# A change to a kernel

A Trainium2 kernel in raw Bass. Each change is traced through the code before it is run; then its result is given, and at the end why.

## The inputs

From the reference program:

~~~python
kernel_name = 'mk_audio_tower_d1_tok_aud1d512_r4_f5ffe8'
~~~

The reference program's inputs, by name, type and shape:

~~~text
x: float32 [64, 4000]
L0_attn_W_in: float32 [644, 128]
L0_attn_conv_w: float32 [384, 1, 4]
L0_attn_conv_b: float32 [384]
L0_attn_dt_bias: float32 [4]
L0_attn_A_log: float32 [4]
L0_attn_D: float32 [4]
L0_attn_norm_w: float32 [256]
L0_attn_W_out: float32 [128, 256]
L0_ffn_gate_w: float32 [128, 16]
L0_ffn_w1: float32 [16, 128, 512]
L0_ffn_b1: float32 [16, 512]
L0_ffn_w2: float32 [16, 512, 128]
L0_ffn_b2: float32 [16, 128]
L0_ffn_sw1: float32 [128, 512]
L0_ffn_sb1: float32 [512]
L0_ffn_sw2: float32 [512, 128]
L0_ffn_sb2: float32 [128]
~~~

## The kernel

This version passes the check below. Parts that the changes do not touch are left out, as marked.

~~~python
from contextlib import ExitStack
import numpy as np
import concourse.bass as bass
from concourse import mybir
F32 = mybir.dt.float32
F16 = mybir.dt.float16
BF16 = mybir.dt.bfloat16
I32 = mybir.dt.int32
U32 = mybir.dt.uint32
ALU = mybir.AluOpType
ACT = mybir.ActivationFunctionType
AX = mybir.AxisListType
B, S = 64, 33
HOP = 128
NBLK = S + 1
TOK = 3 * S
T = -(-B // 3)
PAIRS = T // 2
BANKS = -(-T // 4)
PAIR = 2 * TOK
NTOK = B * S
D, DIN, NST, NH, HD = 128, 256, 64, 4, 64
E, HID, HC = 16, 512, 4
CAP = NTOK // E
EPS = 1e-5
MAIN = 128
LEFT = CAP - MAIN
NL = E * LEFT
SLOTB = 16
SLOTA = -(-CAP // SLOTB)
ROW = D + E
GROUPS = 3
BIG = 4096.0
VALUE0 = T * TOK // 2
XCUT = ((0, 2), (2, 6), (6, 12), (12, 17), (17, 22))
AHEAD = 8
NORM1 = ((0, 8), (8, 16), (16, T))
NORM2 = ((0, 14), (14, 18), (18, T))
DIGITS = 15
QUARTER = E // 4
def program(nc, a):
    ctx = ExitStack()
    with ctx:
        def sb(name, shape, dt=F32):
            return ctx.enter_context(nc.sbuf_tensor(name, shape, dt))
        def sem(name):
            return ctx.enter_context(nc.semaphore(name))
        xT = sb("xT", [128, 2, T * TOK])
        wtok = sb("wtok", [128, 2 * D])
        w_in = sb("w_in", [128, 644])
        w_out_raw = sb("w_out_raw", [128, 2, D])
        d_eye = sb("d_eye", [TOK, NH, TOK])
        w_out = sb("w_out", [128, 2, D])
        cols = sb("cols", [128, 17])
        norm_w, conv_w, conv_b = cols[:, 0:2], cols[:, 2:14], cols[:, 14:17]
# ... lines 56 to 73 left out
        def const(n):
            nonlocal at
            at += n
            return consts[:, at - n:at]
# ... lines 78 to 92 left out
        uT = sb("uT", [128, T * TOK])
        o = sb("o", [TOK, T, D + 1])
        table = sb("table", [TOK, T, ROW])
        stats = sb("stats", [TOK, T, 6])
        small = sb("small", [TOK, 8, T])
        mean, rstd, s_sum, s_dif, s_sq, s_var, shift = (small[:, n, :] for n in range(7))
        zero = sb("zero", [128, D])
        half_neg = sb("half_neg", [TOK, T])
        share = sb("share", [128, 1])
        eps16 = sb("eps16", [TOK, 2])
        dtw = sb("dtw", [TOK, 9, T * NH])
        dt_x, dt_abs, dt_exp, dt_log, dt, decay, bias_s, dt_c, ln_dt = (dtw[:, n, :] for n in range(9))
        rms = sb("rms", [TOK, 2, T])
        exp_a = sb("exp_a", [TOK, NH])
        decay_p = sb("decay_p", [TOK, 2, NH])
        work = sb("work", [128, 7300])
        used = [0]
        def carve(p, *shape):
            n = int(np.prod(shape))
            used[0] += n
            assert used[0] <= 7300
            ap = work[0:p, used[0] - n:used[0]]
            names = "abcd"[:len(shape)]
            if len(shape) == 1:
                return ap
            return ap.rearrange(f"p ({' '.join(names)}) -> p {' '.join(names)}", **dict(zip(names[1:], shape[1:])))
        conv = carve(128, 3, PAIR)
        tanh3 = carve(128, 2, PAIR)
        tanhz = carve(128, 2, PAIR)
        xs = carve(128, 2, PAIR)
        bs = carve(NST, PAIR)
        cs = carve(NST, PAIR)
        tanhb = carve(128, PAIR)
        zs = carve(128, 2, PAIR)
        xrow = carve(TOK, 2, DIN)
        lmask = carve(TOK, 2, NH, TOK)
        gm = carve(TOK, 2, NH, TOK)
        yg = carve(128, 2, PAIR)
        ysq = carve(128, 2, PAIR)
        ysum = carve(128, PAIR)
        yg_last = carve(128, 2, PAIR)
        ysum_last = carve(128, PAIR)
        used[0] = 0
        got = carve(128, E + 1, ROW)
        ys = carve(128, 4, D)
        yl = carve(NL, 2, D)
        hid = carve(128, 2, HC, PAIR)
        stage = carve(TOK, 2, 2, D)
        xe = xT[:, 0, 0:E * CAP].rearrange("p (e c) -> p e c", e=E)
        ye = uT[:, 0:E * CAP].rearrange("p (e c) -> p e c", e=E)
        mx = sb("mx", [TOK, T])
        den = sb("den", [TOK, T])
# ... lines 145 to 190 left out
        ps = ctx.enter_context(nc.psum_tensor("ps", [128, 8, 512], F32))
# ... lines 192 to 196 left out
        h_mm, h_sb, st_a = sem("h_mm"), sem("h_sb"), sem("st_a")
        var_ok, pow_ok, u_ok, uT_mm, uT_sb = sem("var_ok"), sem("pow_ok"), sem("u_ok"), sem("uT_mm"), sem("uT_sb")
        dt_mm, dtx_ok, log_ok, dec_ok, cum_mm, cum_ok = (sem(n) for n in (
            "dt_mm", "dtx_ok", "log_ok", "dec_ok", "cum_mm", "cum_ok"))
        v_step, a_step, p_step = sem("v_step"), sem("a_step"), sem("p_step")
        ua_ok, u2a_ok, shift_ok = sem("ua_ok"), sem("u2a_ok"), sem("shift_ok")
        prep_v, prep_p, exp_a_ok = sem("prep_v"), sem("prep_p"), sem("exp_a_ok")
        x_mm, bc_mm, z_mm, y_mm, seg_mm, xtr_mm, g_mm, o_mm = (sem(n) for n in (
            "x_mm", "bc_mm", "z_mm", "y_mm", "seg_mm", "xtr_mm", "g_mm", "o_mm"))
        raw_ok, taps, tanh_b, tanh_z, tanh_x, exp_ok, xrow_ok, o_sb = (sem(n) for n in (
            "raw_ok", "taps", "tanh_b", "tanh_z", "tanh_x", "exp_ok", "xrow_ok", "o_sb"))
        bc_ok, yd_ok, yg_ok, xs_ok, zs_ok, gm_ok, dec_p, ysq_ok = (sem(n) for n in (
            "bc_ok", "yd_ok", "yg_ok", "xs_ok", "zs_ok", "gm_ok", "dec_p", "ysq_ok"))
        tap_v, tap0_ok, sq_p, ms_ok, rms_ok, skip_ok, dtc_ok, ln_ok = (sem(n) for n in (
            "tap_v", "tap0_ok", "sq_p", "ms_ok", "rms_ok", "skip_ok", "dtc_ok", "ln_ok"))
        h2_ok, st2_ok, u2_ok, u2T_mm, u2T_sb, hb_ok = (sem(n) for n in (
            "h2_ok", "st2_ok", "u2_ok", "u2T_mm", "u2T_sb", "hb_ok"))
        lg_mm, sm_v, sm_a, prob_ok, pT_mm, pT_sb, tab_st = (sem(n) for n in (
            "lg_mm", "sm_v", "sm_a", "prob_ok", "pT_mm", "pT_sb", "tab_st"))
        cmp_ok, cnt_mm, srch_v, l1_mm, hid_ok, l2_mm, stg_ok, out_st = (sem(n) for n in (
            "cmp_ok", "cnt_mm", "srch_v", "l1_mm", "hid_ok", "l2_mm", "stg_ok", "out_st"))
        out_st = [sem("out_st0"), sem("out_st1")]
        tot_ok, off_mm, pos_ok, posT_mm, hot_ok, lst_mm, lst_ok, lst_st = (sem(n) for n in (
            "tot_ok", "off_mm", "pos_ok", "posT_mm", "hot_ok", "lst_mm", "lst_ok", "lst_st"))
        zero_ok, odd_st = sem("zero_ok"), sem("odd_st")
        added, joined = [sem("added0"), sem("added1")], sem("joined")
        hot_a = sem("hot_a")
        dg_ok, idx_mm, idx_ok = sem("dg_ok"), sem("idx_mm"), sem("idx_ok")
        got_ld = [sem(f"got_ld{n}") for n in range(E + 1)]
# ... lines 226 to 228 left out
        table_dram = nc.dram_tensor("table_dram", (T * TOK, ROW), F32).ap()
        out = a["out"]
        odd_dram = nc.dram_tensor("odd_dram", (NTOK, D), F32).ap()
        block = ctx.enter_context(nc.Block())
        def tile_of(ap, t, n=1):
            return ap[:, bass.ds(t * TOK, n * TOK)]
        def pair(i):
            return not isinstance(i, int) or 0 <= i < PAIRS
        def last(i):
            return isinstance(i, int) and i == PAIRS - 1
        def ps_h(t, n=1):
            return psf[0:TOK, bass.ds(t * 128, n * 128)]
        XA, XB, BC = ps[:, 0, 0:PAIR], ps[:, 0, PAIR:2 * PAIR], ps[:, 1, 0:PAIR]
        Z = ps[:, 2, 0:2 * PAIR]
        SEG = [ps[0:TOK, 3 + j, 0:NH * TOK] for j in range(2)]
        G = [ps[0:TOK, 3 + j, NH * TOK:(NH + 1) * TOK] for j in range(2)]
        Y = ps[:, 5, 0:2 * PAIR].rearrange("p (c n) -> p c n", c=2)
        XR = ps[0:TOK, 6, :].rearrange("p (j c) -> p j c", j=2)
        O = ps[0:TOK, 7, 0:2 * (D + 1)].rearrange("p (j c) -> p j c", j=2)
        @block.sync
        def _(sp):
            for dst, name, key in (
                    (wtok[:, :], "wtok", "wtok"), *((xT[:, :, c * TOK:n * TOK], c, n) for c, n in XCUT), (w_in[:, :], "w_in", "w_in"),
                    (ident[:, :], "ident", "ident"), (rows[:, :], "rows", "rows"), (tri[:, :], "tri", "tri"),
                    (mask32[:, :], "mask", "mask"), (cols[:, :], "cols", "cols"),
                    (w_out_raw[:, :, :], "w_out", "w_out"), (gate_w[:, :], "gate_w", "gate"),
                    (consts[:, :], "consts", "consts"), (sw1[:, :], "sw1", "sw1"), (sw2[:, :, :], "sw2", "sw2"),
                    (sb2[:, :], "sb2", "sb2"), (biases[:, :], "biases", "biases"),
                    (w1[:, :, :], "w1", "w1"), (w2[:, :, :], "w2", "w2")):
                if isinstance(name, int):
                    sp.dma_start(dst, a["xT"][:, :, name * TOK:key * TOK]).then_inc(x_ld[name], 16)
                    continue
                sp.dma_start(dst, a[name]).then_inc(ld[key], 16)
            sp.wait_ge(zero_ok, 1)
            sp.dma_start(odd_dram.rearrange("(p r) c -> p r c", r=B // 2),
                         zero[0:NTOK // (B // 2), :].unsqueeze(1).broadcast_to([NTOK // (B // 2), B // 2, D])).then_inc(odd_st, 16)
            sp.wait_ge(prob_ok, 2)
            sp.dma_start(table_dram.rearrange("(t p) c -> p t c", p=TOK), table[:, :, :]).then_inc(tab_st, 16)
            with sp.Fori(0, PAIRS // 2) as i:
                for q in range(2):
                    sp.wait_ge(stg_ok, 2 * i + q + 1)
                    sp.dma_start(out[bass.ds((2 * i + q) * PAIR, PAIR), :].rearrange("(j p) c -> p j c", p=TOK),
                                 stage[:, q, :, :]).then_inc(out_st[q], 16)
            sp.wait_ge(stg_ok, PAIRS)
            sp.dma_start(out[(PAIRS - 1) * PAIR:NTOK - S, :], stage[:, 0, 0, :]).then_inc(out_st[0], 16)
            sp.dma_start(out[NTOK - S:NTOK, :], stage[0:S, 0, 1, :]).then_inc(out_st[0], 16)
        @block.tensor
        def _(pe):
            def project(p):
                if pair(p) and pair(p - 1):
                    pe.wait_ge(taps, 3 * p)
                if pair(p):
                    for dst, c in ((XA, 256), (XB, 384)):
                        mm = pe.matmul(dst, w_in[:, c:c + 128], tile_of(uT, 2 * p, 2), start=True, stop=True)
                    mm.then_inc(x_mm, 1)
                    pe.matmul(BC, w_in[:, 512:640], tile_of(uT, 2 * p, 2), start=True, stop=True).then_inc(bc_mm, 1)
            def block_mm(i):
                if pair(i):
                    if pair(i - 1):
                        pe.wait_ge(gm_ok, i)
                    pe.wait_ge(dec_p, i + 1)
                    for j in range(2):
                        for hh in range(NH):
                            pe.matmul(SEG[j][:, hh * TOK:(hh + 1) * TOK],
                                      decay_p[:, j, hh:hh + 1].broadcast_to([TOK, TOK]), tri[:, :],
                                      start=(hh == 0), stop=False, skip_group_check=True)
                        mm = pe.matmul(SEG[j], ident16[0:TOK, 0:TOK],
                                       mask[:, :].unsqueeze(1).broadcast_to([TOK, NH, TOK]),
                                       start=False, stop=True, skip_group_check=True)
                    mm.then_inc(seg_mm, 1)
                    pe.wait_ge(bc_ok, i + 1)
                    for j in range(2):
                        mm = pe.matmul(G[j], bs[:, j * TOK:(j + 1) * TOK], cs[:, j * TOK:(j + 1) * TOK],
                                       start=True, stop=True)
                    mm.then_inc(g_mm, 1)
                if pair(i - 1):
                    pe.wait_ge(skip_ok, i)
                    pe.wait_ge(xrow_ok, i)
                    if pair(i - 2):
                        pe.wait_ge(yg_ok, i - 1)
                    for j in range(2):
                        for hh in range(NH):
                            mm = pe.matmul(Y[64 * (hh % 2):64 * (hh % 2) + 64, hh // 2, j * TOK:(j + 1) * TOK],
                                           xrow[:, j, hh * HD:(hh + 1) * HD], gm[:, j, hh, :], start=True, stop=True)
                    mm.then_inc(y_mm, 1)
                if pair(i):
                    pe.wait_ge(xs_ok, i + 1)
                    for j in range(2):
                        for c in range(2):
                            mm = pe.transpose(XR[:, j, c * 128:(c + 1) * 128], xs[:, c, j * TOK:(j + 1) * TOK],
                                              ident[:, :])
                    mm.then_inc(xtr_mm, 1)
                    if pair(i - 1):
                        pe.wait_ge(zs_ok, i)
                    for c in range(2):
                        mm = pe.matmul(Z[:, c * PAIR:(c + 1) * PAIR], w_in[:, c * 128:(c + 1) * 128],
                                       tile_of(uT, 2 * i, 2), start=True, stop=True)
                    mm.then_inc(z_mm, 1)
                if pair(i - 2):
                    yg_, ysum_ = (yg_last, ysum_last) if last(i - 2) else (yg, ysum)
                    pe.wait_ge(yg_ok, i - 1)
                    pe.wait_ge(ysq_ok, i - 1)
                    if pair(i - 3):
                        pe.wait_ge(o_sb, i - 2)
                    for j in range(2):
                        for c in range(2):
                            pe.matmul(O[:, j, 0:D], yg_[:, c, j * TOK:(j + 1) * TOK], w_out[:, c, :],
                                      start=(c == 0), stop=(c == 1))
                        mm = pe.matmul(O[:, j, D:D + 1], ysum_[:, j * TOK:(j + 1) * TOK], share[:, :],
                                       start=True, stop=True)
                    mm.then_inc(o_mm, 1)
            pe.wait_ge(ld["wtok"], 16)
            for t in range(T):
                if t in x_ld:
                    pe.wait_ge(x_ld[t], 16)
                for half in range(2):
# ... lines 345 to 347 left out
            pe.wait_ge(ld["ident"], 16)
            def turn_tiles(t0, t1, src, even, odd, turned, alone=0):
                for t in range(t0, t1):
                    if t < alone:
                        pe.wait_ge(even, t + 1)
                    elif t % 2:
                        pe.wait_ge(odd, (t - alone) // 2 + 1)
                    else:
                        pe.wait_ge(even, alone + (t - alone) // 2 + 1)
                    pe.transpose(psf[:, t * 128:t * 128 + TOK], src[:, t, 0:D], ident[0:TOK, 0:TOK]).then_inc(turned, 1)
            for k, (t0, t1) in enumerate(NORM1):
                pe.wait_ge(h_sb, -(-t1 // 4))
                turn_tiles(t0, t1, u, u_ok, ua_ok, uT_mm)
                if k == 0:
                    pe.wait_ge(ld["w_in"], 16)
                    pe.wait_ge(uT_sb, 2)
                    project(0)
# ... lines 365 to 371 left out
            pe.wait_ge(dec_ok, 1)
            pe.matmul(ps[0:TOK, 7, 0:T * NH], tri[:, :], decay, start=True, stop=True).then_inc(cum_mm, 1)
            pe.wait_ge(prep_v, 3)
            block_mm(0)
# ... lines 376 to 384 left out
            def l1(p):
                for c in range(HC):
                    mm = pe.matmul(ps[:, 2 * (p % 2) + c // 2, (c % 2) * PAIR:(c % 2 + 1) * PAIR],
                                   sw1[:, c * 128:(c + 1) * 128], tile_of(uT, 2 * p, 2), start=True, stop=True)
                mm.then_inc(l1_mm, 1)
            def l2(p):
                pe.wait_ge(hid_ok, p + 1)
                if p >= 2:
                    pe.wait_ge(stg_ok, p - 1)
                for j in range(2):
                    for c in range(HC):
                        mm = pe.matmul(ps[0:TOK, 4 + p % 2, j * D:(j + 1) * D], hid[:, p % 2, c, j * TOK:(j + 1) * TOK],
                                       sw2[:, c, :], start=(c == 0), stop=(c == HC - 1))
                mm.then_inc(l2_mm, 1)
            pe.wait_ge(ld["gate"], 16)
            pe.wait_ge(zs_ok, PAIRS)
            pe.wait_ge(yg_ok, PAIRS)
            turn_tiles(*NORM2[0], table, u2_ok, u2a_ok, u2T_mm, NORM2[0][1])
            for t in range(T):
# ... lines 404 to 421 left out
            for m in range(DIGITS):
                pe.wait_ge(cmp_ok, m + 1)
                pe.matmul(ps[:, 7, 0:3], same16[:, :], cnt[:, :], start=True, stop=True).then_inc(cnt_mm, 1)
                if m % 2:
                    l1(m // 2 + 2)
# ... lines 427 to 430 left out
            pe.matmul(ps[:, 7, 0:6], same_e, pre[:, :], start=True, stop=False)
            pe.matmul(ps[:, 7, 0:6], below, tot[:, :], start=False, stop=True).then_inc(off_mm, 1)
            l2(8)
            pe.wait_ge(pos_ok, 1)
# ... lines 435 to 449 left out
            pe.matmul(ps[0:NL, 7, 32:32 + NL], sel16[0:QUARTER * SLOTA, :], dgl[:, :], start=True, stop=True)
            pe.matmul(ps[0:NL, 7, 16:17], dgl[:, :], sel16[0:QUARTER * SLOTA, 0:1], start=True, stop=True).then_inc(idx_mm, 1)
            for b in range(SLOTB):
                mm = pe.matmul(ps[:, 6, 256:256 + E], slide16[0:QUARTER * SLOTA, SLOTB - b:SLOTB - b + MAIN],
# ... lines 454 to 461 left out
            def first(e):
                pe.wait_ge(got_ld[e], 16)
                if e:
                    pe.wait_ge(xe_sb, e)
                pe.transpose(ps[:, 6 + e % 2, 128 + 0:256], got[:, e, 0:D], ident[:, :]).then_inc(xe_mm, 1)
            def layer1(e):
                pe.wait_ge(xe_sb, e + 2)
                if e >= 2:
                    pe.wait_ge(e1_ok, e - 1)
                b = 2 * (e % 2)
                for c in range(HC):
                    mm = pe.matmul(ps[:, b + c // 2, (c % 2) * CAP:(c % 2 + 1) * CAP], w1[:, e, c * 128:(c + 1) * 128],
                                   xe[:, e, :], start=True, stop=True)
                mm.then_inc(e1_mm, 1)
            def layer2(e):
                pe.wait_ge(e1_ok, e + 1)
                if e >= 2:
                    pe.wait_ge(ys_ok, e - 1)
                for c in range(HC):
                    mm = pe.matmul(ps[:, 4 + e % 2, 0:CAP], w2[:, e, c * D:(c + 1) * D], hid[:, e % 2, c, 0:CAP],
                                   start=(c == 0), stop=(c == HC - 1))
                mm.then_inc(e2_mm, 1)
            def turn(e):
                pe.wait_ge(ye_ok, e + 1)
                if e >= 2:
                    pe.wait_ge(ys_ok, e - 1)
                pe.transpose(ps[:, 4 + e % 2, 256:384], ye[:, e, 0:MAIN], ident[:, :]).then_inc(yt_mm, 1)
# ... lines 489 to 500 left out
            pe.wait_ge(yel_ok, 1)
            pe.transpose(ps[0:NL, 6, 0:D], yel[:, :], ident[:, :]).then_inc(yt_mm, 1)
            pe.wait_ge(left_ok, 1)
            pe.matmul(ps[0:NL, 6, 256:256 + D], eqm[:, :], yl[:, 0, :], start=True, stop=True).then_inc(left_mm, 1)
        @block.scalar
        def _(act):
            def last_tap(p):
                if pair(p):
                    act.wait_ge(x_mm, p + 1)
                    if pair(p - 1):
                        act.wait_ge(xs_ok, p)
                    for c in range(2):
                        tp = act.activation(conv[:, c, :], ps[:, 0, c * PAIR:(c + 1) * PAIR], ACT.Identity,
                                            scale=conv_w[:, 4 * c + 3:4 * c + 4], bias=conv_b[:, c:c + 1])
                    tp.then_inc(tap0_ok, 1)
                    act.wait_ge(bc_mm, p + 1)
                    act.activation(conv[:, 2, :], BC, ACT.Identity, scale=conv_w[:, 11:12], bias=conv_b[:, 2:3])\
                       .then_inc(tap0_ok, 1)
            def half_tanh(p):
                if pair(p):
                    act.wait_ge(taps, 3 * p + 3)
                    act.activation(tanhb[:, :], conv[:, 2, :], ACT.Tanh, scale=0.5).then_inc(tanh_b, 1)
                    act.activation(tanh3[:, 0:2, :], conv[:, 0:2, :], ACT.Tanh, scale=0.5).then_inc(tanh_x, 1)
            def block_act(i):
                if pair(i):
                    act.wait_ge(g_mm, i + 1)
                    for j in range(2):
                        for hh in range(NH):
                            ex_ = act.activation(lmask[:, j, hh, :], SEG[j][:, hh * TOK:(hh + 1) * TOK], ACT.Exp,
                                                 bias=bias_s[:, bass.ds((2 * i + j) * NH + hh, 1)])
                    ex_.then_inc(exp_ok, 1)
                    act.wait_ge(xtr_mm, i + 1)
                    if pair(i - 1):
                        act.wait_ge(y_mm, i)
                    act.activation(xrow[:, :, :], XR, ACT.Copy).then_inc(xrow_ok, 1)
                    act.wait_ge(z_mm, i + 1)
                    act.activation(tanhz[:, :, :].rearrange("p c n -> p (c n)"), Z, ACT.Tanh, scale=0.5).then_inc(tanh_z, 1)
                half_tanh(i + 1)
                if pair(i - 2):
                    act.wait_ge(o_mm, i - 1)
                    act.activation(o[:, bass.ds(2 * (i - 2), 2), :], O, ACT.Copy).then_inc(o_sb, 1)
            act.wait_ge(p_step, 1)
            act.activation(tanhz[0:TOK, 0, 0:T], half_neg[:, :], ACT.Exp).then_inc(a_step, 1)
            def keep_h(g):
                n = min(4, T - 4 * g)
                act.wait_ge(h_mm, 4 * g + n)
                act.activation(h[:, 4 * g:4 * g + n, :].rearrange("p t c -> p (t c)"), ps_h(4 * g, n), ACT.Copy)\
                   .then_inc(h_sb, 1)
            def normalise(t0, t1, src, dst, ok):
                for t in range(t0 + 1, t1, 2):
                    act.activation(dst[:, t, 0:D], src[:, t, :], ACT.Identity, scale=rstd[:, t:t + 1],
                                   bias=shift[:, t:t + 1]).then_inc(ok, 1)
            def keep_turned(g, turned, kept):
                n = min(4, T - 4 * g)
                act.wait_ge(turned, 4 * g + n)
                act.activation(tile_of(uT, 4 * g, n).rearrange("p (t c) -> p t c", t=n),
                               psf[:, g * 512:g * 512 + n * 128].rearrange("p (t c) -> p t c", t=n)[:, :, 0:TOK],
                               ACT.Copy).then_inc(kept, 1)
            for g in range(4):
                keep_h(g)
# ... lines 561 to 563 left out
                keep_h(g)
            for g in range(2):
                keep_turned(g, uT_mm, uT_sb)
            act.wait_ge(shift_ok, 2)
            normalise(*NORM1[1], h, u, ua_ok)
            act.wait_ge(ld["cols"], 16)
            last_tap(0)
            for g in range(2, 4):
                keep_turned(g, uT_mm, uT_sb)
            act.wait_ge(shift_ok, 3)
            normalise(*NORM1[2], h, u, ua_ok)
            for g in range(4, BANKS):
                keep_turned(g, uT_mm, uT_sb)
# ... lines 577 to 579 left out
            act.wait_ge(dtx_ok, 1)
            act.activation(dt_abs, dt_x, ACT.Abs).then_inc(a_step, 1)
            act.wait_ge(a_step, 2)
            act.activation(dt_exp, dt_abs, ACT.Exp, scale=-1.0).then_inc(a_step, 1)
            act.wait_ge(a_step, 3)
            act.activation(dt_log, dt_exp, ACT.Ln, bias=1.0).then_inc(log_ok, 1)
            last_tap(1)
            act.wait_ge(dtc_ok, 1)
            act.activation(ln_dt, dt_c, ACT.Ln).then_inc(ln_ok, 1)
            act.activation(tanhz[:, 0, 0:1], ident[:, 0:1], ACT.Tanh).then_inc(a_step, 1)
            act.wait_ge(a_step, 4)
            act.wait_ge(cum_ok, 1)
            block_act(0)
            for i in range(1, 3):
                last_tap(i + 1)
                block_act(i)
            with act.Fori(3, PAIRS - 1) as i:
                last_tap(i + 1)
                block_act(i)
            block_act(PAIRS - 1)
            block_act(PAIRS)
            block_act(PAIRS + 1)
            for k, (t0, t1) in enumerate(NORM2):
                if k:
                    act.wait_ge(shift_ok, 3 + k)
                    normalise(t0, t1, h, table, u2a_ok)
                for g in range(t0 // 4, BANKS if t1 == T else t1 // 4):
                    keep_turned(g, u2T_mm, u2T_sb)
            act.wait_ge(sm_v, 1)
            act.activation(ex[:, :, :], prob[:, 0:T, :], ACT.Exp).then_inc(sm_a, 1)
            act.wait_ge(ld["biases"], 16)
            def gelu(p, q):
                act.wait_ge(l1_mm, p + 1)
                for c in range(HC):
                    g_ = act.activation(hid[:, q, c, :], ps[:, 2 * q + c // 2, (c % 2) * PAIR:(c % 2 + 1) * PAIR],
                                        ACT.Gelu_apprx_tanh, bias=sb1[:, c:c + 1])
                g_.then_inc(hid_ok, 1)
# ... lines 617 to 633 left out
        def _(pool):
            pool.memset(half_neg[:, :], -0.5).then_inc(p_step, 1)
            pool.memset(zero[:, :], 0.0).then_inc(zero_ok, 1)
            pool.memset(ones[:, :], 1.0).then_inc(prep_p, 1)
            pool.memset(share[:, :], 1.0 / DIN).then_inc(prep_p, 1)
            pool.memset(eps16[:, :], 16 * EPS).then_inc(prep_p, 1)
            pool.memset(prob[:, :, :], -1.0).then_inc(prep_p, 1)
            pool.wait_ge(p_step, 1)
            def root(k, t0, t1):
                pool.wait_ge(var_ok, k)
                pool.tensor_tensor(rstd[:, t0:t1], s_var[:, t0:t1], half_neg[:, t0:t1], ALU.pow).then_inc(pow_ok, 1)
# ... lines 645 to 654 left out
                wo = pool.tensor_scalar(w_out[:, c, :], w_out_raw[:, c, :], norm_w[:, c:c + 1], None, ALU.mult)
            wo.then_inc(prep_v, 1)
            pool.wait_ge(ld["rows"], 16)
            pool.tensor_tensor(d_eye[:, :, :], ident[0:TOK, 0:TOK].unsqueeze(1).broadcast_to([TOK, NH, TOK]),
                               d_row.unsqueeze(2).broadcast_to([TOK, NH, TOK]), ALU.mult).then_inc(p_step, 1)
            pool.wait_ge(p_step, 2)
            pool.wait_ge(dec_ok, 1)
            def pair_decay(i):
                pool.tensor_copy(decay_p[:, :, :].rearrange("p j h -> p (j h)"), decay[:, bass.ds(2 * NH * i, 2 * NH)])\
                    .then_inc(dec_p, 1)
            pair_decay(0)
            def block_pool(i):
                if pair(i + 1) and pair(i):
                    pool.wait_ge(seg_mm, i + 1)
                    pair_decay(i + 1)
                if pair(i):
                    pool.wait_ge(gm_ok, i + 1)
                    for j in range(2):
                        sk = pool.tensor_tensor(gm[:, j, :, :], gm[:, j, :, :], d_eye[:, :, :], ALU.add)
                    sk.then_inc(skip_ok, 1)
                if pair(i - 2):
                    if isinstance(i, int) and i == 2:
                        pool.wait_ge(prep_p, 3)
                    pool.wait_ge(o_sb, i - 1)
                    ms, rs = (rms[:, k, bass.ds(2 * (i - 2), 2)] for k in range(2))
                    pool.tensor_tensor(ms, o[:, bass.ds(2 * (i - 2), 2), D], eps16[:, :], ALU.add)\
                        .then_inc(ms_ok, 1)
                    pool.wait_ge(ms_ok, i - 1)
                    pool.tensor_tensor(rs, ms, half_neg[:, 0:2], ALU.pow).then_inc(rms_ok, 1)
                if pair(i - 1) and not last(i - 1):
                    pool.wait_ge(yg_ok, i)
                    pool.tensor_tensor(ysq[:, :, :], yg[:, :, :], yg[:, :, :], ALU.mult).then_inc(sq_p, 1)
                    pool.wait_ge(sq_p, i)
                    pool.tensor_tensor(ysum[:, :], ysq[:, 0, :], ysq[:, 1, :], ALU.add).then_inc(ysq_ok, 1)
            for i in range(3):
                block_pool(i)
            with pool.Fori(3, PAIRS - 1) as i:
                block_pool(i)
            block_pool(PAIRS - 1)
            root(4, *NORM2[0])
# ... lines 695 to 714 left out
            def fetch(e):
                pool.indirect_dma_start(got[:, e, :], None, table_dram, bass.IndirectOffsetOnAxis(idx[:, e:e + 1], 0))\
                    .then_inc(got_ld[e], 16)
# ... lines 718 to 735 left out
            pool.wait_ge(added[1], 16 * (E // 2))
            eight = lambda ap: ap.rearrange("(p r) c -> p (r c)", r=8)
            pool.dma_start(eight(out[0:NTOK, :]), eight(odd_dram), accum_op=ALU.add, max_dma_last_dim=8 * D * 4).then_inc(joined, 16)
            pool.wait_ge(joined, 16)
        @block.vector
        def _(dve):
            done = [0]
            def chain(ins):
                done[0] += 1
                ins.then_inc(v_step, 1)
                dve.wait_ge(v_step, done[0])
            def earlier_taps(p):
                if pair(p):
                    for n in range(1, 4):
                        for c in range(3):
                            if n == 1:
                                dve.wait_ge(tap0_ok, 2 * p + 1 + (c == 2))
                            else:
                                dve.wait_ge(tap_v, 6 * p + 3 * (n - 2) + c + 1)
                            dst = conv[:, c, :].rearrange("p (s k) -> p s k", k=S)
                            src = (XA, XB, BC)[c].rearrange("p (s k) -> p s k", k=S)
                            dve.scalar_tensor_tensor(dst[:, :, n:S], src[:, :, 0:S - n],
                                                     conv_w[:, 4 * c + 3 - n:4 * c + 4 - n], dst[:, :, n:S],
                                                     ALU.mult, ALU.add).then_inc(tap_v if n < 3 else taps, 1)
            def gate_x(p):
                if pair(p):
                    dve.wait_ge(tanh_b, p + 1)
                    dve.scalar_tensor_tensor(bs[:, :], tanhb[0:NST, :], 1.0, conv[0:NST, 2, :], ALU.add, ALU.mult)
                    dve.scalar_tensor_tensor(cs[:, :], tanhb[NST:2 * NST, :], 1.0, conv[NST:2 * NST, 2, :], ALU.add, ALU.mult)\
                        .then_inc(bc_ok, 1)
                    dve.wait_ge(tanh_x, p + 1)
                    if pair(p - 1):
                        dve.wait_ge(xtr_mm, p)
                    dve.scalar_tensor_tensor(xs[:, :, :], tanh3[:, 0:2, :], 1.0, conv[:, 0:2, :], ALU.add, ALU.mult)\
                        .then_inc(xs_ok, 1)
            def block_dve(i):
                if pair(i):
                    dve.wait_ge(exp_ok, i + 1)
                    if pair(i - 1):
                        dve.wait_ge(y_mm, i)
                    for j in range(2):
                        g_ = dve.tensor_tensor(gm[:, j, :, :], lmask[:, j, :, :],
                                               G[j].unsqueeze(1).broadcast_to([TOK, NH, TOK]), ALU.mult)
                    g_.then_inc(gm_ok, 1)
                gate_x(i + 1)
                if pair(i - 1):
                    dve.wait_ge(y_mm, i)
                    dve.wait_ge(zs_ok, i)
                    if last(i - 1):
                        dve.tensor_tensor(yg_last[:, :, :], Y, zs[:, :, :], ALU.mult).then_inc(yg_ok, 1)
                        dve.wait_ge(yg_ok, PAIRS)
                        dve.wait_ge(ysq_ok, PAIRS - 1)
                        chain(dve.tensor_tensor(ysq[:, :, :], yg_last[:, :, :], yg_last[:, :, :], ALU.mult))
                        dve.tensor_tensor(ysum_last[:, :], ysq[:, 0, :], ysq[:, 1, :], ALU.add).then_inc(ysq_ok, 1)
                    else:
                        if pair(i - 2):
                            dve.wait_ge(o_mm, i - 1)
                        dve.tensor_tensor(yg[:, :, :], Y, zs[:, :, :], ALU.mult).then_inc(yg_ok, 1)
                if pair(i - 3):
                    dve.wait_ge(rms_ok, i - 2)
                    for j in range(2):
                        dve.scalar_tensor_tensor(h[:, 2 * (i - 3) + j, :], o[:, 2 * (i - 3) + j, 0:D],
                                                 rms[:, 1, bass.ds(2 * (i - 3) + j, 1)], h[:, 2 * (i - 3) + j, :],
                                                 ALU.mult, ALU.add).then_inc(h2_ok, 1)
                    for j in range(2):
                        dve.wait_ge(h2_ok, 2 * (i - 3) + j + 1)
                        dve.bn_stats(stats[:, 2 * (i - 3) + j, :], h[:, 2 * (i - 3) + j, :]).then_inc(st2_ok, 1)
                if pair(i):
                    dve.wait_ge(tanh_z, i + 1)
                    if pair(i - 1):
                        dve.wait_ge(yg_ok, i)
                    dve.scalar_tensor_tensor(zs[:, :, :].rearrange("p c n -> p (c n)"),
                                             tanhz[:, :, :].rearrange("p c n -> p (c n)"), 1.0, Z, ALU.add, ALU.mult)\
                        .then_inc(zs_ok, 1)
            def variance(t0, t1):
                me, qe, mo, qo = (stats[:, t0:t1, k] for k in (1, 2, 4, 5))
                m_, s_, d_, q_, v_ = (ap[:, t0:t1] for ap in (mean, s_sum, s_dif, s_sq, s_var))
                dve.tensor_tensor(d_, me, mo, ALU.subtract)
                dve.tensor_tensor(s_, me, mo, ALU.add)
                chain(dve.tensor_tensor(q_, qe, qo, ALU.add))
                dve.tensor_scalar(m_, s_, 0.5, None, ALU.mult)
                dve.tensor_scalar(q_, q_, 1.0 / D, EPS, ALU.mult, ALU.add)
                chain(dve.scalar_tensor_tensor(d_, d_, 0.25, d_, ALU.mult, ALU.mult))
                dve.tensor_tensor(v_, q_, d_, ALU.add).then_inc(var_ok, 1)
            def normalise(k, t0, t1, src, dst, ok, shared=True):
                dve.wait_ge(pow_ok, k)
                if shared:
                    dve.scalar_tensor_tensor(shift[:, t0:t1], mean[:, t0:t1], -1.0, rstd[:, t0:t1], ALU.mult, ALU.mult)\
                        .then_inc(shift_ok, 1)
                for t in range(t0, t1, 2 if shared else 1):
                    dve.tensor_scalar(dst[:, t, 0:D], src[:, t, :], mean[:, t:t + 1], rstd[:, t:t + 1],
                                      ALU.subtract, ALU.mult).then_inc(ok, 1)
            for k, (t0, t1) in enumerate(NORM1):
                for t in range(t0, t1):
                    dve.wait_ge(h_sb, t // 4 + 1)
                    dve.bn_stats(stats[:, t, :], h[:, t, :]).then_inc(st_a, 1)
                if k:
                    normalise(k, *NORM1[k - 1], h, u, u_ok)
# ... lines 834 to 850 left out
            dve.scalar_tensor_tensor(tiles(decay), tiles(dt), -1.0, per_tile(exp_a[:, :]), ALU.mult, ALU.mult)\
                .then_inc(dec_ok, 1)
            dve.tensor_scalar(dt_c, dt, 1e-19, 0.25, ALU.max, ALU.mult).then_inc(dtc_ok, 1)
            earlier_taps(1)
            dve.wait_ge(cum_mm, 1)
            dve.wait_ge(ln_ok, 1)
            dve.tensor_tensor(bias_s, ln_dt, ps[0:TOK, 7, 0:T * NH], ALU.subtract).then_inc(cum_ok, 1)
            block_dve(0)
# ... lines 859 to 864 left out
            block_dve(PAIRS - 1)
            dve.wait_ge(st2_ok, NORM2[0][1])
            variance(*NORM2[0])
            block_dve(PAIRS)
            normalise(4, *NORM2[0], h, table, u2_ok, shared=False)
            for k in (1, 2):
                block_dve(PAIRS + k)
                dve.wait_ge(st2_ok, NORM2[k][1])
                variance(*NORM2[k])
                normalise(4 + k, *NORM2[k], h, table, u2_ok)
# ... lines 875 to 889 left out
            def add_rows(p):
                dve.wait_ge(l2_mm, p + 1)
                if p >= 2:
                    dve.wait_ge(out_st[p % 2], 16 * (p // 2))
                dve.tensor_tensor(stage[:, p % 2, :, :].rearrange("p j c -> p (j c)"), ps[0:TOK, 4 + p % 2, 0:2 * D],
                                  h[:, 2 * p:2 * p + 2, :].rearrange("p j c -> p (j c)"), ALU.add).then_inc(stg_ok, 1)
# ... lines 896 to 986 left out
            def take(e):
                dve.wait_ge(xe_mm, e + 2)
                dve.tensor_copy(xe[:, e, 0:MAIN], ps[:, 6 + e % 2, 128:256]).then_inc(xe_sb, 1)
            def bias2(e):
                dve.wait_ge(e2_mm, e + 1)
                dve.tensor_scalar(ye[:, e, :], ps[:, 4 + e % 2, 0:CAP], b2[:, e:e + 1], None, ALU.add).then_inc(ye_ok, 1)
            def scale(e):
                dve.wait_ge(yt_mm, e + 1)
                if e >= 4:
                    dve.wait_ge(added[e % 2], 16 * (e // 2 - 1))
                dve.tensor_scalar(ys[:, e % 4, :], ps[:, 4 + e % 2, 256:384], got[:, e, D + e:D + e + 1], None,
                                  ALU.mult).then_inc(ys_ok, 1)
# ... lines 999 to 1018 left out
def constants():
# ... lines 1020 to 1029 left out
    parts = [
        same, below,
        np.tile([k * 4.0 ** (DIGITS - 1 - m) if m < DIGITS else 0.0 for m in range(DIGITS + 1) for k in range(4)], (128, 1)),
        np.tile(np.arange(16.0), (128, 1)),
# ... lines 1034 to 1047 left out
def layout(i):
# ... lines 1049 to 1051 left out
    conv_w = i["L0_attn_conv_w"][:, 0, :].reshape(3, 128, 4).transpose(1, 0, 2).reshape(128, 12)
    cols = np.concatenate([
        i["L0_attn_norm_w"].reshape(2, 128).T, conv_w, i["L0_attn_conv_b"].reshape(3, 128).T], axis=1)
    return {
# ... lines 1056 to 1058 left out
        "rows": np.tile(np.concatenate([i["L0_attn_dt_bias"], i["L0_attn_A_log"], i["L0_attn_D"]]), (TOK, 1)),
# ... lines 1060 to 1063 left out
        "sb2": np.tile(i["L0_ffn_sb2"], (TOK, 1)),
# ... lines 1065 to 1069 left out
def kernel(**inputs):
    import concourse.bacc as bacc
    from concourse.bass_utils import run_bass_kernel_spmd
    nc = bacc.Bacc("TRN2", target_bir_lowering=False, num_devices=1)
    arrays = layout({k: np.asarray(v) for k, v in inputs.items()}) | constants()
    arrays = {k: np.ascontiguousarray(v) for k, v in arrays.items()}
    aps = {k: nc.dram_tensor("in_" + k, v.shape, F32, kind="ExternalInput").ap() for k, v in arrays.items()}
    aps["out"] = nc.dram_tensor("out_rows", (NTOK + NL, D), F32, kind="ExternalOutput").ap()
    program(nc, aps)
    r = run_bass_kernel_spmd(nc, [{"in_" + k: v for k, v in arrays.items()}], core_ids=[0])
    return r.results[0]["out_rows"][:NTOK].reshape(B, S, D)
~~~

## The check

Each version is built for the chip and then run in the instruction-level simulator with its race detector on. The run must end, and the outputs must be finite and agree with the reference within bounds. A version can fail by a data race, a semaphore race, a deadlock, NaN or inf, wrong values, a read of memory that it has not written, or a refusal by the build. The simulator fills memory that was never written with NaN and refuses most reads of bytes that still belong to an earlier tile.

## Change 1, to the kernel above

~~~diff
--- before.py
+++ after.py
@@ -37,6 +37,7 @@
 NORM1 = ((0, 8), (8, 16), (16, T))
 NORM2 = ((0, 14), (14, 18), (18, T))
 DIGITS = 15
+WORK = 7300
 QUARTER = E // 4
 def program(nc, a):
     ctx = ExitStack()
@@ -105,18 +106,19 @@
         rms = sb("rms", [TOK, 2, T])
         exp_a = sb("exp_a", [TOK, NH])
         decay_p = sb("decay_p", [TOK, 2, NH])
-        work = sb("work", [128, 7300])
+        work = sb("work", [128, WORK])
         used = [0]
         def carve(p, *shape):
             n = int(np.prod(shape))
             used[0] += n
-            assert used[0] <= 7300
+            assert used[0] <= WORK
             ap = work[0:p, used[0] - n:used[0]]
             names = "abcd"[:len(shape)]
             if len(shape) == 1:
                 return ap
             return ap.rearrange(f"p ({' '.join(names)}) -> p {' '.join(names)}", **dict(zip(names[1:], shape[1:])))
         conv = carve(128, 3, PAIR)
+        tap1 = carve(128, 3, PAIR)
         tanh3 = carve(128, 2, PAIR)
         tanhz = carve(128, 2, PAIR)
         xs = carve(128, 2, PAIR)
@@ -129,9 +131,8 @@
         gm = carve(TOK, 2, NH, TOK)
         yg = carve(128, 2, PAIR)
         ysq = carve(128, 2, PAIR)
-        ysum = carve(128, PAIR)
         yg_last = carve(128, 2, PAIR)
-        ysum_last = carve(128, PAIR)
+        ysq_last = carve(128, 2, PAIR)
         used[0] = 0
         got = carve(128, E + 1, ROW)
         ys = carve(128, 4, D)
@@ -207,8 +208,9 @@
             "raw_ok", "taps", "tanh_b", "tanh_z", "tanh_x", "exp_ok", "xrow_ok", "o_sb"))
         bc_ok, yd_ok, yg_ok, xs_ok, zs_ok, gm_ok, dec_p, ysq_ok = (sem(n) for n in (
             "bc_ok", "yd_ok", "yg_ok", "xs_ok", "zs_ok", "gm_ok", "dec_p", "ysq_ok"))
-        tap_v, tap0_ok, sq_p, ms_ok, rms_ok, skip_ok, dtc_ok, ln_ok = (sem(n) for n in (
-            "tap_v", "tap0_ok", "sq_p", "ms_ok", "rms_ok", "skip_ok", "dtc_ok", "ln_ok"))
+        conv_ok = sem("conv_ok")
+        tap_v, tap0_ok, ms_ok, rms_ok, skip_ok, dtc_ok, ln_ok = (sem(n) for n in (
+            "tap_v", "tap0_ok", "ms_ok", "rms_ok", "skip_ok", "dtc_ok", "ln_ok"))
         h2_ok, st2_ok, u2_ok, u2T_mm, u2T_sb, hb_ok = (sem(n) for n in (
             "h2_ok", "st2_ok", "u2_ok", "u2T_mm", "u2T_sb", "hb_ok"))
         lg_mm, sm_v, sm_a, prob_ok, pT_mm, pT_sb, tab_st = (sem(n) for n in (
@@ -278,10 +280,10 @@
                 if pair(p) and pair(p - 1):
                     pe.wait_ge(taps, 3 * p)
                 if pair(p):
+                    pe.matmul(BC, w_in[:, 512:640], tile_of(uT, 2 * p, 2), start=True, stop=True).then_inc(bc_mm, 1)
                     for dst, c in ((XA, 256), (XB, 384)):
                         mm = pe.matmul(dst, w_in[:, c:c + 128], tile_of(uT, 2 * p, 2), start=True, stop=True)
                     mm.then_inc(x_mm, 1)
-                    pe.matmul(BC, w_in[:, 512:640], tile_of(uT, 2 * p, 2), start=True, stop=True).then_inc(bc_mm, 1)
             def block_mm(i):
                 if pair(i):
                     if pair(i - 1):
@@ -325,7 +327,7 @@
                                        tile_of(uT, 2 * i, 2), start=True, stop=True)
                     mm.then_inc(z_mm, 1)
                 if pair(i - 2):
-                    yg_, ysum_ = (yg_last, ysum_last) if last(i - 2) else (yg, ysum)
+                    yg_, ysq_ = (yg_last, ysq_last) if last(i - 2) else (yg, ysq)
                     pe.wait_ge(yg_ok, i - 1)
                     pe.wait_ge(ysq_ok, i - 1)
                     if pair(i - 3):
@@ -334,8 +336,9 @@
                         for c in range(2):
                             pe.matmul(O[:, j, 0:D], yg_[:, c, j * TOK:(j + 1) * TOK], w_out[:, c, :],
                                       start=(c == 0), stop=(c == 1))
-                        mm = pe.matmul(O[:, j, D:D + 1], ysum_[:, j * TOK:(j + 1) * TOK], share[:, :],
-                                       start=True, stop=True)
+                        for c in range(2):
+                            mm = pe.matmul(O[:, j, D:D + 1], ysq_[:, c, j * TOK:(j + 1) * TOK], share[:, :],
+                                           start=(c == 0), stop=(c == 1))
                     mm.then_inc(o_mm, 1)
             pe.wait_ge(ld["wtok"], 16)
             for t in range(T):
@@ -504,22 +507,23 @@
             pe.matmul(ps[0:NL, 6, 256:256 + D], eqm[:, :], yl[:, 0, :], start=True, stop=True).then_inc(left_mm, 1)
         @block.scalar
         def _(act):
-            def last_tap(p):
+            def last_taps(p):
                 if pair(p):
-                    act.wait_ge(x_mm, p + 1)
-                    if pair(p - 1):
-                        act.wait_ge(xs_ok, p)
-                    for c in range(2):
-                        tp = act.activation(conv[:, c, :], ps[:, 0, c * PAIR:(c + 1) * PAIR], ACT.Identity,
-                                            scale=conv_w[:, 4 * c + 3:4 * c + 4], bias=conv_b[:, c:c + 1])
-                    tp.then_inc(tap0_ok, 1)
-                    act.wait_ge(bc_mm, p + 1)
-                    act.activation(conv[:, 2, :], BC, ACT.Identity, scale=conv_w[:, 11:12], bias=conv_b[:, 2:3])\
-                       .then_inc(tap0_ok, 1)
+                    for mm_, cc in ((bc_mm, (2,)), (x_mm, (0, 1))):
+                        act.wait_ge(mm_, p + 1)
+                        if pair(p - 1):
+                            act.wait_ge(xs_ok, p)
+                        for c in cc:
+                            raw = (XA, XB, BC)[c]
+                            act.activation(conv[:, c, :], raw, ACT.Identity,
+                                           scale=conv_w[:, 4 * c + 3:4 * c + 4], bias=conv_b[:, c:c + 1])
+                            tp = act.activation(tap1[:, c, :], raw, ACT.Copy, scale=conv_w[:, 4 * c + 2:4 * c + 3])
+                        tp.then_inc(tap0_ok, 1)
             def half_tanh(p):
                 if pair(p):
-                    act.wait_ge(taps, 3 * p + 3)
+                    act.wait_ge(conv_ok, 2 * p + 1)
                     act.activation(tanhb[:, :], conv[:, 2, :], ACT.Tanh, scale=0.5).then_inc(tanh_b, 1)
+                    act.wait_ge(conv_ok, 2 * p + 2)
                     act.activation(tanh3[:, 0:2, :], conv[:, 0:2, :], ACT.Tanh, scale=0.5).then_inc(tanh_x, 1)
             def block_act(i):
                 if pair(i):
@@ -567,7 +571,7 @@
             act.wait_ge(shift_ok, 2)
             normalise(*NORM1[1], h, u, ua_ok)
             act.wait_ge(ld["cols"], 16)
-            last_tap(0)
+            last_taps(0)
             for g in range(2, 4):
                 keep_turned(g, uT_mm, uT_sb)
             act.wait_ge(shift_ok, 3)
@@ -583,7 +587,7 @@
             act.activation(dt_exp, dt_abs, ACT.Exp, scale=-1.0).then_inc(a_step, 1)
             act.wait_ge(a_step, 3)
             act.activation(dt_log, dt_exp, ACT.Ln, bias=1.0).then_inc(log_ok, 1)
-            last_tap(1)
+            last_taps(1)
             act.wait_ge(dtc_ok, 1)
             act.activation(ln_dt, dt_c, ACT.Ln).then_inc(ln_ok, 1)
             act.activation(tanhz[:, 0, 0:1], ident[:, 0:1], ACT.Tanh).then_inc(a_step, 1)
@@ -591,10 +595,10 @@
             act.wait_ge(cum_ok, 1)
             block_act(0)
             for i in range(1, 3):
-                last_tap(i + 1)
+                last_taps(i + 1)
                 block_act(i)
             with act.Fori(3, PAIRS - 1) as i:
-                last_tap(i + 1)
+                last_taps(i + 1)
                 block_act(i)
             block_act(PAIRS - 1)
             block_act(PAIRS)
@@ -659,11 +663,20 @@
                                d_row.unsqueeze(2).broadcast_to([TOK, NH, TOK]), ALU.mult).then_inc(p_step, 1)
             pool.wait_ge(p_step, 2)
             pool.wait_ge(dec_ok, 1)
+            def second_last_tap(p):
+                if pair(p):
+                    for k, cs_ in enumerate((slice(2, 3), slice(0, 2))):
+                        pool.wait_ge(taps, 3 * p + (1, 3)[k])
+                        dst, src = (ap[:, cs_, :].rearrange("p c (s k) -> p c s k", k=S) for ap in (conv, tap1))
+                        pool.tensor_tensor(dst[:, :, :, 1:S], dst[:, :, :, 1:S], src[:, :, :, 0:S - 1], ALU.add)\
+                            .then_inc(conv_ok, 1)
             def pair_decay(i):
                 pool.tensor_copy(decay_p[:, :, :].rearrange("p j h -> p (j h)"), decay[:, bass.ds(2 * NH * i, 2 * NH)])\
                     .then_inc(dec_p, 1)
+            second_last_tap(0)
             pair_decay(0)
             def block_pool(i):
+                second_last_tap(i + 1)
                 if pair(i + 1) and pair(i):
                     pool.wait_ge(seg_mm, i + 1)
                     pair_decay(i + 1)
@@ -683,9 +696,7 @@
                     pool.tensor_tensor(rs, ms, half_neg[:, 0:2], ALU.pow).then_inc(rms_ok, 1)
                 if pair(i - 1) and not last(i - 1):
                     pool.wait_ge(yg_ok, i)
-                    pool.tensor_tensor(ysq[:, :, :], yg[:, :, :], yg[:, :, :], ALU.mult).then_inc(sq_p, 1)
-                    pool.wait_ge(sq_p, i)
-                    pool.tensor_tensor(ysum[:, :], ysq[:, 0, :], ysq[:, 1, :], ALU.add).then_inc(ysq_ok, 1)
+                    pool.tensor_tensor(ysq[:, :, :], yg[:, :, :], yg[:, :, :], ALU.mult).then_inc(ysq_ok, 1)
             for i in range(3):
                 block_pool(i)
             with pool.Fori(3, PAIRS - 1) as i:
@@ -746,12 +757,12 @@
                 dve.wait_ge(v_step, done[0])
             def earlier_taps(p):
                 if pair(p):
-                    for n in range(1, 4):
-                        for c in range(3):
-                            if n == 1:
-                                dve.wait_ge(tap0_ok, 2 * p + 1 + (c == 2))
+                    for n in range(2, 4):
+                        for k, c in enumerate((2, 0, 1)):
+                            if n == 2:
+                                dve.wait_ge(tap0_ok, 2 * p + 1 + (k > 0))
                             else:
-                                dve.wait_ge(tap_v, 6 * p + 3 * (n - 2) + c + 1)
+                                dve.wait_ge(tap_v, 3 * p + k + 1)
                             dst = conv[:, c, :].rearrange("p (s k) -> p s k", k=S)
                             src = (XA, XB, BC)[c].rearrange("p (s k) -> p s k", k=S)
                             dve.scalar_tensor_tensor(dst[:, :, n:S], src[:, :, 0:S - n],
@@ -769,6 +780,28 @@
                     dve.scalar_tensor_tensor(xs[:, :, :], tanh3[:, 0:2, :], 1.0, conv[:, 0:2, :], ALU.add, ALU.mult)\
                         .then_inc(xs_ok, 1)
             def block_dve(i):
+                if pair(i - 3):
+                    dve.wait_ge(rms_ok, i - 2)
+                    for j in range(2):
+                        dve.scalar_tensor_tensor(h[:, 2 * (i - 3) + j, :], o[:, 2 * (i - 3) + j, 0:D],
+                                                 rms[:, 1, bass.ds(2 * (i - 3) + j, 1)], h[:, 2 * (i - 3) + j, :],
+                                                 ALU.mult, ALU.add).then_inc(h2_ok, 1)
+                    for j in range(2):
+                        dve.wait_ge(h2_ok, 2 * (i - 3) + j + 1)
+                        dve.bn_stats(stats[:, 2 * (i - 3) + j, :], h[:, 2 * (i - 3) + j, :]).then_inc(st2_ok, 1)
+                if pair(i - 1):
+                    dve.wait_ge(y_mm, i)
+                    dve.wait_ge(zs_ok, i)
+                    if last(i - 1):
+                        dve.tensor_tensor(yg_last[:, :, :], Y, zs[:, :, :], ALU.mult).then_inc(yg_ok, 1)
+                        dve.wait_ge(yg_ok, PAIRS)
+                        dve.wait_ge(ysq_ok, PAIRS - 1)
+                        dve.tensor_tensor(ysq_last[:, :, :], yg_last[:, :, :], yg_last[:, :, :], ALU.mult)\
+                           .then_inc(ysq_ok, 1)
+                    else:
+                        if pair(i - 2):
+                            dve.wait_ge(o_mm, i - 1)
+                        dve.tensor_tensor(yg[:, :, :], Y, zs[:, :, :], ALU.mult).then_inc(yg_ok, 1)
                 if pair(i):
                     dve.wait_ge(exp_ok, i + 1)
                     if pair(i - 1):
@@ -778,28 +811,6 @@
                                                G[j].unsqueeze(1).broadcast_to([TOK, NH, TOK]), ALU.mult)
                     g_.then_inc(gm_ok, 1)
                 gate_x(i + 1)
-                if pair(i - 1):
-                    dve.wait_ge(y_mm, i)
-                    dve.wait_ge(zs_ok, i)
-                    if last(i - 1):
-                        dve.tensor_tensor(yg_last[:, :, :], Y, zs[:, :, :], ALU.mult).then_inc(yg_ok, 1)
-                        dve.wait_ge(yg_ok, PAIRS)
-                        dve.wait_ge(ysq_ok, PAIRS - 1)
-                        chain(dve.tensor_tensor(ysq[:, :, :], yg_last[:, :, :], yg_last[:, :, :], ALU.mult))
-                        dve.tensor_tensor(ysum_last[:, :], ysq[:, 0, :], ysq[:, 1, :], ALU.add).then_inc(ysq_ok, 1)
-                    else:
-                        if pair(i - 2):
-                            dve.wait_ge(o_mm, i - 1)
-                        dve.tensor_tensor(yg[:, :, :], Y, zs[:, :, :], ALU.mult).then_inc(yg_ok, 1)
-                if pair(i - 3):
-                    dve.wait_ge(rms_ok, i - 2)
-                    for j in range(2):
-                        dve.scalar_tensor_tensor(h[:, 2 * (i - 3) + j, :], o[:, 2 * (i - 3) + j, 0:D],
-                                                 rms[:, 1, bass.ds(2 * (i - 3) + j, 1)], h[:, 2 * (i - 3) + j, :],
-                                                 ALU.mult, ALU.add).then_inc(h2_ok, 1)
-                    for j in range(2):
-                        dve.wait_ge(h2_ok, 2 * (i - 3) + j + 1)
-                        dve.bn_stats(stats[:, 2 * (i - 3) + j, :], h[:, 2 * (i - 3) + j, :]).then_inc(st2_ok, 1)
                 if pair(i):
                     dve.wait_ge(tanh_z, i + 1)
                     if pair(i - 1):
~~~

### Trace

1. The hunks in order.
- `WORK = 7300` names the size of `work`. `tap1` [128,3,198] is carved after `conv`, `ysum` and `ysum_last` go, and `ysq_last` [128,2,198] comes.
- Semaphores: `conv_ok` is added and `sq_p` is removed.
- `project`: the BC matmul (bank 1) moves ahead of XA and XB (bank 0).
- `block_mm`: column D of O (bank 7) becomes two accumulated matmuls over `ysq_`.
- ACT: `last_taps` fills `conv` and `tap1`, BC first. `half_tanh` waits on `conv_ok` instead of `taps`.
- Pool: `second_last_tap` adds `tap1` into `conv`. It is called for pair 0 before `pair_decay(0)`, then at the head of each `block_pool`. The `ysum` add goes, along with its `sq_p` wait.
- DVE: `earlier_taps` keeps n=2,3 in channel order 2,0,1. In `block_dve` the i-3 and i-1 parts move ahead of the `gm` part.

2. Space. B=64 and S=33 give TOK=99, PAIR=198, T=22, PAIRS=11. The old first carve is 594+396+396+396+198+198+198+396+512+792+792+396+396+198+396+198 = 6452 floats. The new one is 6452+594-198-198+396 = 7046, under 7300. The tensor `work` keeps its size.

3. Do the shifted offsets break the overlay? `hid` covers 3216..4800 and now lies on the tail of `zs`, on `xrow`, `lmask` and the head of `gm`. `stage` covers 4800..5312, inside `gm` (4670..5462). The first `gelu` follows `l1_mm`. The printed PE code waits `zs_ok` 11 and `yg_ok` 11 before the second-norm work. `yg_ok` 11 follows `y_mm` 11, after which `gm`, `xrow` and `lmask` have no reader. `got` covers 0..2448, over `conv`, `tap1`, `tanh3`, `tanhz`, `xs` and the head of `bs`, whose last readers feed the table. The exact line of the first `l1` is left out; the printed waits close the rest.

4. Column D of O. For each j, the D-wide group ends with `stop=(c == 1)` before column D starts. Its c=0 matmul has `start=True`, which by the Trainium skill (PSUM) clears written bits over the bank and not data. The c=1 matmul finds the bit of column D set and adds. The value is the sum of both halves over DIN, as before. Both `yg_ok` and `ysq_ok` are awaited, and for the last pair DVE writes `ysq_last` after `dve.wait_ge(yg_ok, PAIRS)`.

5. Banks in the convolution. ACT reads BC in bank 1 after `bc_mm` while PE writes bank 0. It reads bank 0 after `x_mm`. DVE reads BC after `tap0_ok` 2p+1 and XA, XB after 2p+2, each increment riding on ACT's last read of that group. PE overwrites at p only after `taps` 3p. No pair of engines shares a bank unordered.

6. Counts. `tap_v` gains 3 a pair: p=0 waits 1,2,3; p=5 waits 16,17,18; p=10 waits 31,32,33. `taps` at 3p+1 is channel 2 and at 3p+3 all channels, matching `(1, 3)[k]`. `conv_ok` gains 2 a pair, matching 2p+1 and 2p+2. The weight `4 * c + 2` and shift 1 equal the removed n=1 tap. The next write of `conv` and `tap1` waits `xs_ok` p, which lies behind `conv_ok`, `tanh_x` and `gate_x`.

7. New operands. `second_last_tap` is Pool on SBUF only. `tap1` is ACT from PSUM with a [128,1] scale. The Trainium skill gives ACTIVATE scale and bias as immediates or pointer operands, but does not say whether the builder limits Copy; nothing printed contradicts it.

8. Where does ACT first wait on `conv_ok`? `half_tanh(0)` is not among the printed calls, since `block_act(0)` calls `half_tanh(1)`. Its place can still be fixed. `last_tap(1)` in the passing code runs `act.wait_ge(xs_ok, 1)`. The first `xs_ok` comes from `gate_x(0)`, which starts with `dve.wait_ge(tanh_b, 1)`, and `tanh_b` is raised in `half_tanh`. Pair 0's tanh must therefore precede `last_tap(1)` on ACT. It must also follow `last_tap(0)`, since `taps` 3 needs `tap0_ok`. Between those two calls the only unprinted lines are 577 to 579, ahead of `act.wait_ge(dtx_ok, 1)`. No hunk touches them. Pair 0's tanh is therefore ahead of `dt_abs`, `dt_exp` and `dt_log` on ACT.

9. Who raises `conv_ok` to 1? Only Pool, in `second_last_tap(0)`. On Pool that call stands after `pool.wait_ge(p_step, 2)` and `pool.wait_ge(dec_ok, 1)`. Pool's stream is in order, so the add of pair 0 cannot issue before `dec_ok` is 1.

10. Who raises `dec_ok`? DVE, on the instruction that writes `tiles(decay)` from `tiles(dt)`. Could `dt` be ready without `dt_log`? The chain on ACT is `dt_abs`, `dt_exp`, `dt_log = Ln(dt_exp + 1)` with `.then_inc(log_ok, 1)`, the log part of a softplus. After `dec_ok` the printed DVE code holds no `log_ok` wait and takes `dt_c` straight from `dt`. So `dt` is complete before the decay instruction, and that needs `log_ok` 1. The lines that combine it (834 to 850) are left out, but `dt_log` has no other printed use.

11. Closing the ring. ACT stands in `half_tanh(0)` at `act.wait_ge(conv_ok, 1)`. Pool stands at `pool.wait_ge(dec_ok, 1)`. DVE cannot produce `dec_ok` until ACT finishes `dt_log`, which is behind the wait ACT stands at. In the old code ACT waited `taps` 3 there, from DVE alone, and Pool's decay wait was not in the path. The new dependence passes through Pool after its decay wait. No timing opens the ring.

12. Remaining places. In `block_dve` the moved i-1 part waits `y_mm` i and `zs_ok` i, both from earlier trips or from PE work needing `skip_ok` i. The i-3 part waits `rms_ok` i-2, raised in Pool's block i-1, which is behind `o_sb` i-2, raised in ACT's block i-1. Neither needs trip i of DVE. Within these trips Pool's `second_last_tap(i+1)` needs `taps` of pair i+1, which feed `gate_x(i+1)`; for pair 1, `earlier_taps(1)` is printed before `block_dve(0)`. No second ring shows in the printed lines.

13. Weighing. Arithmetic, counts, banks and space close. The first fault met is the start-up ring ACT `conv_ok` → Pool `dec_ok` → DVE `log_ok` → ACT, certain on every schedule and before any output is written. It rests on the forced placement of pair 0's tanh in lines 577 to 579. The forecast is a deadlock.

Verdict before the run: it deadlocks (chance of passing: 5 in 100).

### Result

The version deadlocked.

~~~text
DeadlockException: Deadlock detected!
simulate(): machine quiescent with 20 timeline(s) still parked — deadlock:
  core 0 I-1271: parked on SemWait { wait: SyncWait { sync_type: semaphore, id: 168, ant_name: Some("conv_ok"), wait_mode: sem_ge_imm, wait_value: Some(1), wait_reg: None }, receive_overhead_ns: 8 }
  core 0 I-1680: parked on SemWait { wait: SyncWait { sync_type: semaphore, id: 132, ant_name: Some("dec_ok"), wait_mode: sem_ge_imm, wait_value: Some(1), wait_reg: None }, receive_overhead_ns: 8 }
  core 0 I-2070: parked on SemWait { wait: SyncWait { sync_type: semaphore, id: 154, ant_name: Some("tanh_b"), wait_mode: sem_ge_imm, wait_value: Some(1), wait_reg: None }, receive_overhead_ns: 7 }
[cut]
~~~

## Trying a fix

Steps 9 and 11 found it: `conv_ok` 1 (I-1271) and `dec_ok` 1 (I-1680) are ACT and Pool. I-2070 on `tanh_b` 1, likely `gate_x(0)`, parks DVE earlier than its supposed `log_ok` wait. The message is cut. `second_last_tap(0)` must precede Pool's decay wait.

~~~diff
--- before.py
+++ after.py
@@ -663,5 +663,4 @@
                                d_row.unsqueeze(2).broadcast_to([TOK, NH, TOK]), ALU.mult).then_inc(p_step, 1)
             pool.wait_ge(p_step, 2)
-            pool.wait_ge(dec_ok, 1)
             def second_last_tap(p):
                 if pair(p):
@@ -675,4 +674,5 @@
                     .then_inc(dec_p, 1)
             second_last_tap(0)
+            pool.wait_ge(dec_ok, 1)
             pair_decay(0)
             def block_pool(i):
~~~

Pool had already reached the `dec_ok` wait, so every wait before it is met. Pair 0's adds then need only `taps` 1 and 3, which lead to `conv_ok`, `tanh_b` and `dec_ok`. `pair_decay(0)` stays behind the decay wait. No count or space changes. A later ring or race that the stall hid is the remaining risk, but the waits of trip i trace back to trip i-1 or to earlier parts of the trip, so a pass is likely. Chance of passing: 86 in 100.

The patched version passed the check.

The run confirms that the ring is gone and that no later wait or race stops this program in the simulator; it was not run on a chip. The patch cures the fault: it reorders one call and one wait, keeps every part of the change and adds no order beyond the call's place. The only printed wait on `tanh_b` is the one in `gate_x`, and only pair 0 waits there for 1, so the message places DVE in `gate_x(0)`. The moved `block_dve` parts were not tested alone. No other printed place needs mending.

## Why change 1 failed

The rule comes from the code: each engine's waits are met in stream order, so an instruction carries every wait ahead of it, even one on data that it does not read. The add of pair 0 reads `conv` and `tap1`, yet it stood behind the wait for `decay`.

Before the change, ACT waited `taps` 3 there, which DVE supplies, so Pool's place behind `dec_ok` did no harm.

A chip would hang too: the Trainium skill (Debugging Trainium Hangs) lists an unsatisfiable set of semaphore waits as a usual cause.

The trace in hindsight. Steps 8 and 9 decided it, and they hold: pair 0's tanh precedes the softplus on ACT, and Pool's add sits behind `dec_ok`. Step 13 closes the ring through `log_ok`, but DVE stopped sooner, at the `tanh_b` wait that step 8 had quoted without using it for the ring. The `log_ok` dependence of steps 10 and 11 rests on the left-out lines 834 to 850 and was not reached. Recounted and right: 6452 and 7046 floats, `hid` 3216..4800, `tap_v` 31, 32, 33. The placement inside lines 577 to 579 was inferred; ACT's park at `conv_ok` 1 supports it. The patched version ran with Copy's scale operand, the new overlay and the moved `block_dve` parts in place, and the check found no fault with them together.

To carry over. When a step is moved to another engine and a consumer's wait moves with it, list every wait already standing ahead of the new instruction on that engine, and follow each to its producer to see whether that producer stands behind the consumer. Check the prologue call for pair 0 apart from the loop trips.
